# A change to a kernel

A Trainium2 kernel in raw Bass. Each change is traced through the code before it is run; then its result is given, and at the end why.

## The inputs

From the reference program:

~~~python
kernel_name = 'mk_adaln_ffn_d1_seqx_r2_9d275b'
~~~

The reference program's inputs, by name, type and shape:

~~~text
x: float32 [16, 512, 512]
fside_16xSxS_0: float32 [16, 512, 512]
cond_64: float32 [16, 64]
mask_BxS_bk0: bool [16, 512]
L0_cond_g_in: float32 [512]
L0_cond_null_attn_bias: float32 [16]
L0_cond_Wq: float32 [512, 1024]
L0_cond_Wkv: float32 [512, 128]
L0_cond_Wo: float32 [1024, 512]
L0_cond_g_out: float32 [512]
L0_ffn_norm_weight: float32 [512]
L0_ffn_router_weight: float32 [16, 512]
L0_ffn_router_bias: float32 [16]
L0_ffn_fc1_weight: float32 [16, 2048, 512]
L0_ffn_fc1_bias: float32 [16, 2048]
L0_ffn_fc2_weight: float32 [16, 512, 2048]
L0_ffn_fc2_bias: float32 [16, 512]
~~~

## The kernel

This version passes the check below. Parts that the changes do not touch are left out, as marked.

~~~python
from contextlib import ExitStack
import concourse.bass as bass
import concourse.mybir as mybir
from concourse.alu_op_type import AluOpType as ALU
F32 = mybir.dt.float32
F32R = mybir.dt.float32r
BF16 = mybir.dt.bfloat16
I32 = mybir.dt.int32
U32 = mybir.dt.uint32
U8 = mybir.dt.uint8
I16 = mybir.dt.int16
U16 = mybir.dt.uint16
# ... lines 13 to 37 left out
CLEARED = 54
ATTEND_SIGNALS = {
    "k_in": 1, "q_in": 1, "xn_out": 1, "bias_in": 4, "weight_out": 1, "weight_in": 1, "k_half": 1, "k_stats": 1,
    "k_rooted": 1, "k_root": 1, "k_scale": 1, "k_normed": 1, "q_half": 1, "q_stats": 1, "q_rooted": 1, "q_root": 1,
    "q_scale": 1, "q_normed": 1, "o_half": 1, "o_stats": 1, "o_rooted": 1, "o_root": 1, "o_scale": 1,
    "y_normed": 1, "kx_turned": 1, "kx_hi_done": 1, "kx_done": 1, "qx_turned": 1, "qx_hi_done": 1, "qx_done": 1,
    "kv_ready": 1, "kv_kept": 1, "k_turned": 1, "kT_hi_done": 1, "kT_done": 1, "v_hi_done": 1, "v_done": 1,
    "q_ready": 2, "q_kept": 2, "q_turned": 2, "qT_hi_done": 2, "qT_done": 2, "null_ready": 1, "null_summed": 1,
    "max_begun": 1, "hide_ready": 1, "bias_ready": 4, "scored": 4, "biased": 4, "tile_max": 4, "max_found": 1,
# ... lines 47 to 70 left out
def make_lists(nc, ctx, io, keep):
    with ExitStack() as scope:
        def sb(name, shape, dt=F32):
            return scope.enter_context(nc.sbuf_tensor("lists_" + name, shape, dt))
        def sem(name):
            return ctx.enter_context(nc.semaphore("lists_" + name))
# ... lines 77 to 90 left out
        with nc.Block() as block:
            @block.sync
            def _(sp):
# ... lines 94 to 98 left out
                for group in keep["signals"].values():
# ... lines 100 to 123 left out
                pool.memset(keep["logits"][:, :, :], 0.0).then_inc(ident_done, 1)
                pool.wait_ge(ident_done, 6)
            @block.scalar
            def _(act):
                act.wait_ge(mask_in, 16)
                nc.scalar.activation(keep["hidden"][:, 0:NT, :], mask8[:, :].rearrange("p (t j) -> p t j", j=P),
                                     ACT.Copy, bias=MASKED, scale=-MASKED).then_inc(hidden_done, 1)
                act.wait_ge(gain_in, 16)
                act.wait_ge(raw_in[0], 16)
                for k in range(KD):
                    nc.scalar.activation(keep["wkv_hi"][:, k, :], keep["wkv_raw"][:, k, :], ACT.Copy, scale=g_col[:, k:k + 1])\
                        .then_inc(keep["hi_done"], 1)
                act.wait_ge(raw_in[1], 32)
                for k in range(KD // 2):
                    nc.scalar.activation(keep["wq_hi"][:, k, :], keep["wq_raw"][0][:, k, :], ACT.Copy, scale=g_col[:, k:k + 1])\
                        .then_inc(keep["hi_done"], 1)
                act.wait_ge(hidden_done, 1)
                act.wait_ge(keep["hi_done"], KD + KD // 2)
            @block.vector
            def _(dve):
                step = Count(dve, keep["setup_step"])
                step.inc(nc.vector.memset(zero[:, :], 0.0))
                step.step(nc.vector.memset(tri[:, :, :], 1.0))
                for q in range(QT - 1):
                    step.inc(nc.vector.memset(tri[:, q, q + 1:QT], 0.0))
                has = keep["has_key"]
                seen4 = seen[:, :].rearrange("p (b q) -> p b q", q=QT)
                has4 = has[:, :].rearrange("p (b q) -> p b q", q=QT)
                dve.wait_ge(mask_in, 16)
                words = mask8[:, :].bitcast(I32).rearrange("p (t j) -> p t j", j=P // 4)
                step.step(nc.vector.tensor_reduce(has[:, :], words, AX_X, ALU.max))
                step.step(nc.vector.tensor_scalar(has[:, :], has[:, :], 0.0, None, ALU.is_gt))
                step.step(nc.vector.tensor_copy(seen4[:, :, 0], has4[:, :, 0]))
                for q in range(1, QT):
                    step.step(nc.vector.tensor_tensor(seen4[:, :, q], seen4[:, :, q - 1], has4[:, :, q], ALU.max))
                pair5 = seen_pair.rearrange("p (b q) k -> p b q k", q=QT)
                for q in range(QT):
                    step.step(nc.vector.tensor_tensor(pair5[:, :, q, :], has4,
                                                      tri[:, q, :].unsqueeze(1).to_broadcast([P, B, QT]), ALU.mult))
                step.inc(nc.vector.tensor_scalar(keep["unseen"][:, :], seen[:, :], -1.0, 1.0, ALU.mult, ALU.add))
                step.step(nc.vector.tensor_tensor_scan(rank_k, pairs, zero[:, :], 0.0, ALU.add, ALU.add))
                ranks = rank_k.rearrange("p (t k) -> p t k", k=QT)
                step.step(nc.vector.tensor_reduce(begin[:, :], seen_pair, AX_X, ALU.add))
                step.step(nc.vector.tensor_tensor(begin[:, :], ranks[:, :, QT - 1], begin[:, :], ALU.subtract))
                step.step(nc.vector.tensor_tensor(carry.rearrange("p (t k) -> p t k", k=QT), ranks,
                                                  spread(begin[:, :], [P, NT, QT]), ALU.subtract))
                step.step(nc.vector.tensor_scalar(carry, carry, 1.0, None, ALU.is_gt))
                dve.wait_ge(iotas_done, 4)
                dve.wait_ge(slots_done, 1)
                step.step(nc.vector.tensor_scalar(diag, diag, 0.0, None, ALU.is_equal))
                name_pairs(nc, step, keep, 0, slot[:, 0:1], hit_k[:, :])
                step.step(nc.vector.tensor_scalar(keep["kl_f"][:, 0, 7:8], rank_k[:, NT * QT - 1:NT * QT], 1.0 - DEPTH, 1.0,
                                                  ALU.add, ALU.max))
                step.step(nc.vector.tensor_copy(keep["kl_i"][:, 0, :], keep["kl_f"][:, 0, :]))
                step.inc(nc.vector.tensor_copy(keep["hit"][:, 0:1], slot[:, 1:2]))
                step.inc(nc.vector.memset(keep["hidden"][:, NT, :], MASKED))
                step.wait()
                keep["steps"] = step.n
def name_pairs(nc, step, keep, a, slot, hit_k):
    kl, hit = keep["kl_f"], keep["hit"]
    step.step(nc.vector.scalar_tensor_tensor(hit_k, keep["rank_k"], slot, keep["pairs"], ALU.is_equal, ALU.mult))
    for c, column in ((0, "key_tile"), (2, "bias_tile"), (3, "off_diag"), (4, "query_tile"), (6, "carry")):
        step.step(nc.vector.scalar_tensor_tensor(keep["junk"], hit_k, 1.0, keep[column], ALU.mult, ALU.mult,
                                                 accum_out=kl[:, a, c:c + 1]))
    step.step(nc.vector.memset(kl[:, a, 7:8], 0.0))
    step.step(nc.vector.tensor_reduce(hit[:, 1:2], hit_k, AX_X, ALU.max))
    step.step(nc.vector.tensor_scalar(hit[:, 1:2], hit[:, 1:2], -float(NONE), float(NONE), ALU.mult, ALU.add))
    for c in (0, 4):
        step.step(nc.vector.tensor_tensor(kl[:, a, c + 1:c + 2], hit[:, 1:2], kl[:, a, c:c + 1], ALU.add))
def fill(engine, keep, piece):
    rows = N // PIECES
    engine.dma_start(keep["xn_dram"][piece * rows:(piece + 1) * rows, :].rearrange("(p n) d -> p (n d)", p=P),
                     f32(keep["wq_hi"][:, 0:KD // 2, :]).rearrange("p k n -> p (k n)")).then_inc(keep["xn_filled"], 16)
def matmul3(nc, out, left, right, first, last):
    (lh, ll), (rh, rl) = left, right
    nc.tensor.matmul(out, lh, rh, start=first, stop=False)
    nc.tensor.matmul(out, lh, rl, start=False, stop=False)
    return nc.tensor.matmul(out, ll, rh, start=False, stop=last)
def attend(nc, ctx, io, keep):
    with ExitStack() as scope:
# ... lines 204 to 210 stand in the diff
            return signals[name]
        def flat(ap):
            return ap.rearrange("p a b -> p (a b)")
        k_x, q_x = sb("k_x", [P, D]), sb("q_x", [P, D])
        k_n, q_n = sb("k_n", [P, D]), sb("q_n", [P, D])
        kx_hi, kx_lo = sb("kx_hi", [P, KD, P], F32R), sb("kx_lo", [P, KD, P], F32R)
        qx_hi, qx_lo = sb("qx_hi", [P, KD, P], F32R), sb("qx_lo", [P, KD, P], F32R)
        kkv = sb("kkv", [P, 3 * DH])
        kT_hi, kT_lo = sb("kT_hi", [P, 2, P], F32R), sb("kT_lo", [P, 2, P], F32R)
        v_hi, v_lo = sb("v_hi", [P, 3 * DH], F32R), sb("v_lo", [P, 3 * DH], F32R)
        q = sb("q", [P, H, DH])
        q_null = sb("q_null", [P, H, DH])
        null_dot = sb("null_dot", [P, H])
        qT_hi, qT_lo = sb("qT_hi", [P, KO, P], F32R), sb("qT_lo", [P, KO, P], F32R)
        bias, sc, spread_w = keep["bias"], keep["sc"], keep["spread_w"]
        hide = sb("hide", [P, P])
        pT_hi, pT_lo = sb("pT_hi", [P, H, P], F32R), sb("pT_lo", [P, H, P], F32R)
        neg_max = sb("neg_max", [P, 2, H])
        neg_new, neg_tile = sb("neg_new", [P, H]), sb("neg_tile", [P, H])
        drop, alpha = sb("drop", [P, H]), sb("alpha", [P, H])
        sums, total, kept_sum = sb("sums", [P, H]), sb("total", [P, 2, H]), sb("kept_sum", [P, H])
        weight = sb("weight", [P, 2, 2, KO])
        weight_T = sb("weight_T", [4 * KO, P])
        null_col = sb("null_col", [P, 1])
        state = sb("state", [P, 2, KO, P])
        oT_hi, oT_lo = sb("oT_hi", [P, KO, P], F32R), sb("oT_lo", [P, KO, P], F32R)
        y, xn = keep["rows"][:, 0, :], keep["rows"][:, 1, :]
        y_sq = sb("y_sq", [P, D], BF16)
        xnT = sb("xnT", [P, KD, P])
        k_st, k_mv, k_r, k_b = sb("k_st", [P, 6]), sb("k_mv", [P, 2]), sb("k_r", [P, 1]), sb("k_b", [P, 1])
        q_st, q_mv, q_r, q_b = sb("q_st", [P, 6]), sb("q_mv", [P, 2]), sb("q_r", [P, 1]), sb("q_b", [P, 1])
        o_st, o_mv, o_r, o_b = sb("o_st", [P, 6]), sb("o_mv", [P, 2]), sb("o_r", [P, 1]), sb("o_b", [P, 1])
        y_ms, y_r = sb("y_ms", [P, 1]), sb("y_r", [P, 1])
        bank = [scope.enter_context(nc.psum_tensor(f"attend_bank{n}", [P, 512], F32)) for n in range(8)]
        b_qx, b_kx, b_kv, b_kT = bank[5], bank[4], bank[0], bank[0]
        b_q, b_qT = (bank[6], bank[5]), (bank[6], bank[3])
        b_s = bank[0], bank[0], bank[7], bank[5]
        b_pT = bank[7], bank[2], bank[1], bank[3]
        b_pv = bank[2], bank[6]
        b_o, b_w, b_xnT, b_lg = bank[4], bank[5], bank[7], bank[1]
        k_in, q_in, xn_out = sem("k_in"), sem("q_in"), sem("xn_out")
        bias_in = sems("bias_in", 4)
        weight_out, weight_in = sem("weight_out"), sem("weight_in")
        k_half, k_stats, k_rooted, k_root, k_scale, k_normed = (
            sem(n) for n in ("k_half", "k_stats", "k_rooted", "k_root", "k_scale", "k_normed"))
        q_half, q_stats, q_rooted, q_root, q_scale, q_normed = (
            sem(n) for n in ("q_half", "q_stats", "q_rooted", "q_root", "q_scale", "q_normed"))
        o_half, o_stats, o_rooted, o_root, o_scale, y_normed = (
            sem(n) for n in ("o_half", "o_stats", "o_rooted", "o_root", "o_scale", "y_normed"))
        kx_turned, kx_hi_done, kx_done = sem("kx_turned"), sem("kx_hi_done"), sem("kx_done")
        qx_turned, qx_hi_done, qx_done = sem("qx_turned"), sem("qx_hi_done"), sem("qx_done")
        kv_ready, kv_kept, k_turned, kT_hi_done, kT_done, v_hi_done, v_done = (
            sem(n) for n in ("kv_ready", "kv_kept", "k_turned", "kT_hi_done", "kT_done", "v_hi_done", "v_done"))
        q_ready, q_kept, q_turned, qT_hi_done, qT_done = (
            sems(n, 2) for n in ("q_ready", "q_kept", "q_turned", "qT_hi_done", "qT_done"))
        null_ready, null_summed, max_begun = sem("null_ready"), sem("null_summed"), sem("max_begun")
        hide_ready = sem("hide_ready")
        bias_ready, scored, biased, tile_max = (
            sems(n, 4) for n in ("bias_ready", "scored", "biased", "tile_max"))
        max_found, max_ready, max_kept, alpha_ready = (
            sem(n) for n in ("max_found", "max_ready", "max_kept", "alpha_ready"))
        probs_ready, pT_turned, pT_hi_done, pT_done = (
            sems(n, 4) for n in ("probs_ready", "pT_turned", "pT_hi_done", "pT_done"))
        sum_kept, sum_ready, inv_ready, weight_ready, weight_turned, weight_copied = (
            sem(n) for n in ("sum_kept", "sum_ready", "inv_ready", "weight_ready", "weight_turned", "weight_copied"))
        pv_ready, pv_scaled, old_scaled, o_ready, oT_hi_done, oT_done = (
            sems(n, 2) for n in ("pv_ready", "pv_scaled", "old_scaled", "o_ready", "oT_hi_done", "oT_done"))
        proj_ready, y_ready, y_squared, y_rooted, y_root = (
            sem(n) for n in ("proj_ready", "y_ready", "y_squared", "y_rooted", "y_root"))
        xn_ready, xn_turned, xnT_copied, logit_ready, logits_kept = (
            sem(n) for n in ("xn_ready", "xn_turned", "xnT_copied", "logit_ready", "logits_kept"))
        wo_in, wo_hi_done, wo_done = sem("wo_in"), sem("wo_hi_done"), sem("wo_done")
        elsewhere = sem("elsewhere")
        null_in, begun, passed = sem("null_in"), sem("begun"), sem("passed")
        lists_out, kl_in = sem("lists_out"), sem("kl_in")
        CONSTANTS = 9
        ident, half = keep["ident"], keep["half"]
        wo_raw = spread_w[:, :, :, :].rearrange("p w g q -> p (w g q)").rearrange("p (k d) -> p k d", d=D)
        def half_wo(a):
            return slice(a * KO // 2, (a + 1) * KO // 2)
# ... lines 291 to 306 left out
        def is_last(edge, on, o):
            return edge and on(o) and not on(o + 1)
        def out_bank(edge, on, o):
            if is_last(edge, on, o):
# ... lines 311 to 320 left out
        with nc.Block() as block:
            @block.sync
            def _(sp):
                def load_key(n):
                    at = number(sp, n, 0, NT - 1)
                    free(sp, k_normed, n)
                    sp.dma_start(k_x[:, :], io["x"][bass.ds(at * P, P), :]).then_inc(k_in, 16)
                def load_query(n):
                    at = number(sp, n, 4, NT - 1)
                    free(sp, q_normed, n)
                    sp.dma_start(q_x[:, :], io["x"][bass.ds(at * P, P), :]).then_inc(q_in, 16)
                def load_bias(n, c):
                    at = number(sp, n, 2, QT * QT - 1)
                    free(sp, biased[c], n)
                    sp.dma_start(bias[:, c * GH:(c + 1) * GH, :],
                                 io["bias"][bass.ds(at * P, P), c * GH * P:(c + 1) * GH * P]
                                 .rearrange("p (h j) -> p h j", h=GH)).then_inc(bias_in[c], 16)
                def weights_out(n):
                    sp.wait_ge(weight_in, n * 32 + 1)
                    alone(sp, passed)
                    done(sp, weight_copied, n)
                    alone(sp, passed)
                    sp.dma_start(keep["weight_dram"], weight_T[:, :]).then_inc(weight_out, 16)
                def load_wo(a):
                    if a == 1:
                        sp.wait_ge(wo_done, 2)
                    sp.dma_start(wo_raw, io["wo"][:, half_wo(a), :]).then_inc(wo_in, 16)
                def weights_in(n, last):
                    to = weights_of(last)
                    if isinstance(n, int) and n == 0:
                        sp.wait_ge(wo_done, 3)
                    sp.wait_ge(weight_out, n * 16 + 17)
                    alone(sp, passed)
                    if last:
                        for c in range(NG):
                            done(sp, biased[c], n)
                            alone(sp, passed)
                    else:
                        free(sp, o_ready[0], n)
                        alone(sp, passed)
                        free(sp, o_ready[1], n)
                    for t in range(2):
                        sp.dma_start(to[t * DH:(t + 1) * DH, :, :, :].rearrange("p w g q -> p (w g q)"),
                                     keep["weight_dram"][t * 2 * KO:(t + 1) * 2 * KO, :]
                                     .rearrange("(o r) q -> o (r q)", o=1).to_broadcast([DH, 2 * KO * P]))\
                            .then_inc(weight_in, 16)
                def store(n):
                    at = number(sp, n, 5, NT)
                    done(sp, xn_ready, n)
                    sp.wait_ge(keep["xn_filled"], 16 * PIECES)
                    sp.dma_start(keep["xn_dram"][bass.ds(at * P, P), :], xn).then_inc(xn_out, 16)
                def load_constants():
                    sp.dma_start(keep["null_k"][:, :], io["null_k"].to_broadcast([P, DH])).then_inc(keep["const_in"], 16)
                    for name in ("g_out", "norm_w"):
                        sp.dma_start(keep[name][:, :], io[name].to_broadcast([P, D])).then_inc(keep["const_in"], 16)
                    sp.dma_start(keep["null_bias"][:, :], io["null_bias"].to_broadcast([P, H])).then_inc(keep["const_in"], 16)
                    sp.dma_start(keep["router_b"][:, :], io["router_b"].to_broadcast([P, E])).then_inc(keep["const_in"], 16)
                    sp.dma_start(keep["router_wT"][:, :, :], io["router_wT"]).then_inc(keep["const_in"], 16)
                def share_list():
                    sp.wait_ge(keep["lists_done"], 1)
                    sp.dma_start(keep["kl_dram"].rearrange("(a p) c -> p a c", p=P), keep["kl_i"][:, :, :]).then_inc(lists_out, 16)
                    sp.wait_ge(lists_out, 17)
                    sp.dma_start(keep["kl"][:, :], keep["kl_dram"].rearrange("(o p) c -> o (p c)", o=1)).then_inc(kl_in, 16)
                def turn(j, on, upto, edge):
                    if edge and on(0) and j == 2:
                        sp.wait_ge(keep["lo_done"], 2 * KD)
                    if on(-2):
                        load_bias(j - 2, 0)
                    if on(0):
                        load_query(j)
                    if on(-4):
                        weights_in(j - 4, is_last(edge, on, -4))
                    if on(0):
                        load_key(j)
                    if edge and on(0) and j == 0:
                        sp.dma_start(null_col[:, :], io["null_v"]).then_inc(null_in, 16)
                        load_constants()
                        share_list()
                    if edge and on(0) and j < 2:
                        load_wo(j)
                    if on(-2):
# ... lines 402 to 407 stand in the diff
                        load_bias(j - 2, 1)
                    if on(-3):
                        weights_out(j - 3)
                turns(sp, turn)
                sp.wait_ge(xn_out, (full_turns(sp) + DEPTH) * 16 + 1)
                alone(sp, passed)
            @block.gpsimd
            def _(pool):
                def root(n, variance, scale, out, ready, steps, signal):
                    done(pool, ready, n)
                    alone(pool, passed)
                    nc.gpsimd.tensor_scalar(out, variance, scale, EPS, ALU.mult, ALU.add).then_inc(steps, 1)
                    done(pool, steps, n)
                    nc.gpsimd.tensor_tensor(out, out, half[:, :], ALU.pow).then_inc(signal, 1)
                def shift(n, out, mean, r, ready, signal):
                    done(pool, ready, n)
                    alone(pool, passed)
                    nc.gpsimd.tensor_scalar(out, mean, r, -1.0, ALU.mult, ALU.mult).then_inc(signal, 1)
                def key_root(n):
                    free(pool, k_normed, n)
                    root(n, k_mv[:, 1:2], 1.0, k_r[:, :], k_stats, k_rooted, k_root)
                    shift(n, k_b[:, :], k_mv[:, 0:1], k_r[:, :], k_root, k_scale)
                def query_root(n):
                    free(pool, q_normed, n)
                    root(n, q_mv[:, 1:2], 1.0, q_r[:, :], q_stats, q_rooted, q_root)
                    shift(n, q_b[:, :], q_mv[:, 0:1], q_r[:, :], q_root, q_scale)
                def out_root(n):
                    free(pool, y_normed, n)
                    root(n, o_mv[:, 1:2], 1.0, o_r[:, :], o_stats, o_rooted, o_root)
                    shift(n, o_b[:, :], o_mv[:, 0:1], o_r[:, :], o_root, o_scale)
                def rms_root(n):
                    free(pool, xn_ready, n)
                    root(n, y_ms[:, :], 1.0 / D, y_r[:, :], y_squared, y_rooted, y_root)
                def gain(n):
                    done(pool, y_normed, n)
                    nc.gpsimd.tensor_tensor(y, y, keep["g_out"][:, :], ALU.mult).then_inc(y_ready, 1)
                def mask_tile(n):
                    kt = number(pool, n, 1, NT)
                    dg = number(pool, n, 3, 1)
                    for c in range(NG):
                        free(pool, bias_ready[c], n)
                    nc.gpsimd.tensor_tensor(hide[:, :], flat(keep["hidden"][:, bass.ds(kt, 1), :]),
                                            flat(keep["causal"][:, bass.ds(dg, 1), :]), ALU.add).then_inc(hide_ready, 1)
                def mask_bias(n, c):
                    g = slice(c * GH, (c + 1) * GH)
                    pool.wait_ge(bias_in[c], n * 16 + 17)
                    done(pool, hide_ready, n)
                    nc.gpsimd.tensor_tensor(bias[:, g, :], bias[:, g, :],
                                            hide[:, :].unsqueeze(1).to_broadcast([P, GH, P]),
                                            ALU.add).then_inc(bias_ready[c], 1)
                def null_products(n):
                    done(pool, q_kept[0], n)
                    done(pool, q_kept[1], n)
                    free(pool, null_summed, n)
                    nc.gpsimd.tensor_tensor(q_null[:, :, :], q[:, :, :],
                                            keep["null_k"][:, :].unsqueeze(1).to_broadcast([P, H, DH]),
                                            ALU.mult).then_inc(null_ready, 1)
                def scale_old(n, b):
                    g = slice(b * 4, (b + 1) * 4)
                    carry = number(pool, n, 6, 1)
                    pool.wait_ge(weight_in, n * 32 + 33)
                    free(pool, o_ready[b], n)
                    nc.gpsimd.tensor_tensor(spread_w[:, 0, g, :],
                                            state[:, bass.ds(carry, 1), g, :].rearrange("p o g t -> p (o g) t"),
                                            spread_w[:, 0, g, :], ALU.mult).then_inc(old_scaled[b], 1)
                def add_new(n, b):
                    g = slice(b * 4, (b + 1) * 4)
                    done(pool, old_scaled[b], n)
                    done(pool, pv_scaled[b], n)
                    free(pool, oT_done[b], n)
                    nc.gpsimd.tensor_tensor(state[:, 1, g, :], spread_w[:, 0, g, :], spread_w[:, 1, g, :],
                                            ALU.add).then_inc(o_ready[b], 1)
                def new_sums(n, carry):
                    done(pool, alpha_ready, n)
                    free(pool, weight_ready, n)
                    free(pool, sum_ready, n)
                    nc.gpsimd.tensor_tensor(kept_sum[:, :], alpha[:, :], flat(total[:, bass.ds(carry, 1), :]), ALU.mult)\
                        .then_inc(sum_kept, 1)
                    for c in range(NG):
                        done(pool, probs_ready[c], n)
                    free(pool, inv_ready, n)
                    done(pool, sum_kept, n)
                    nc.gpsimd.tensor_tensor(total[:, 1, :], kept_sum[:, :], sums[:, :], ALU.add).then_inc(sum_ready, 1)
                def new_weight(n):
                    new = weight[:, :, :, :].rearrange("p t w g -> p w g t")
                    done(pool, inv_ready, n)
                    free(pool, weight_turned, n)
# ... lines 495 to 507 left out
                def turn(j, on, upto, edge):
# ... lines 509 to 512 left out
                    if on(-5) and not is_last(edge, on, -5):
# ... lines 514 to 516 left out
                    if on(-5) and not is_last(edge, on, -5):
# ... lines 518 to 522 left out
                    if on(-5) and not is_last(edge, on, -5):
# ... lines 524 to 540 left out
                    if on(-6) and not is_last(edge, on, -6):
# ... lines 542 to 544 left out
                    if on(-4) and not is_last(edge, on, -4):
# ... lines 546 to 550 left out
            def _(act):
# ... lines 552 to 606 left out
                def weights(n):
                    act.wait_ge(weight_out, n * 16 + 1)
# ... lines 609 to 613 left out
                def out_norm(n, source):
                    free(act, xn_ready, n)
                    normed(n, y, source[:, :], o_r[:, :], o_b[:, :], o_scale, y_normed)
# ... lines 617 to 634 left out
                def turn(j, on, upto, edge):
# ... lines 636 to 653 left out
                    if is_last(edge, on, -3):
# ... lines 655 to 659 left out
                    if on(-3) and not is_last(edge, on, -3):
# ... lines 661 to 695 left out
            def _(dve):
# ... lines 697 to 712 left out
                def out_stats(n, source):
                    done(dve, proj_ready, n)
                    free(dve, o_scale, n)
                    stats(n, source[:, :], o_st, o_mv, o_half, o_stats)
# ... lines 717 to 738 left out
                def add_bias(n, c):
# ... lines 740 to 743 left out
                    nc.vector.scalar_tensor_tensor(flat(sc[:, g, :]), b_s[c][:, :], SCALE, flat(bias[:, g, :]),
                                                   ALU.mult, ALU.add).then_inc(biased[c], 1)
                def highest(n, c):
                    g = slice(c * GH, (c + 1) * GH)
                    done(dve, biased[c], n)
# ... lines 749 to 774 left out
                def scale_new(n, b, last):
                    g = slice(b * 4, (b + 1) * 4)
                    scaled = flat(weights_of(last)[:, 1, g, :])
                    dve.wait_ge(weight_in, n * 32 + 33)
# ... lines 779 to 790 left out
                def last_gain(n):
                    done(dve, y_normed, n)
# ... lines 793 to 796 left out
                def out_rows(n):
                    done(dve, y_root, n)
                    free(dve, xn_turned, n)
                    dve.wait_ge(xn_out, n * 16 + 1)
# ... lines 801 to 834 left out
                def turn(j, on, upto, edge):
# ... lines 836 to 841 left out
                    if is_last(edge, on, -4):
# ... lines 843 to 849 left out
                    if is_last(edge, on, -5):
                        logits_elsewhere(j - 8)
                        at = number(dve, j - 7, 5, NT)
                    if on(-4):
                        scale_new(j - 4, 0, is_last(edge, on, -4))
                    if is_last(edge, on, -4):
# ... lines 856 to 860 left out
                    if on(-4):
                        scale_new(j - 4, 1, is_last(edge, on, -4))
                    if is_last(edge, on, -4):
# ... lines 864 to 909 left out
                    if is_last(edge, on, -6):
# ... lines 911 to 915 left out
                    if on(-7) and not is_last(edge, on, -5):
# ... lines 917 to 923 left out
            def _(pe):
# ... lines 925 to 1002 left out
                def turn(j, on, upto, edge):
                    if on(-2):
                        if edge:
                            pe.wait_ge(biased[0], upto(-3))
                            pe.wait_ge(biased[1], upto(-3))
# ... lines 1008 to 1010 left out
                    if on(-2):
                        if edge:
                            pe.wait_ge(biased[3], upto(-3))
# ... lines 1014 to 1022 left out
                    if on(-2):
                        if edge:
                            pe.wait_ge(biased[2], upto(-3))
# ... lines 1026 to 1028 left out
                    if on(-2):
                        if edge:
                            pe.wait_ge(biased[1], upto(-3))
                            pe.wait_ge(kv_kept, upto(-2))
                            pe.wait_ge(kT_done, upto(-2))
                        pe.wait_ge(biased[0], upto(-2))
                        scores(j - 2, 1)
                    if on(0):
# ... lines 1037 to 1040 left out
                        pe.wait_ge(biased[3], upto(-2))
# ... lines 1042 to 1050 left out
                    if is_last(edge, on, -5):
                        keep_going(13, bank[0])
                    if on(-5) and not is_last(edge, on, -3):
                        if edge and not is_last(edge, on, -5):
                            pe.wait_ge(y_normed, upto(-7) if is_last(edge, on, -4) else upto(-6))
                        pe.wait_ge(kx_done, upto(-1))
                        project(j - 5, out_bank(edge, on, -5))
                    if is_last(edge, on, -6):
# ... lines 1059 to 1064 left out
                    if on(-1):
                        if edge:
                            pe.wait_ge(kv_kept, upto(-2))
                            pe.wait_ge(kT_done, upto(-2))
                            pe.wait_ge(biased[0], upto(-2))
                        pe.wait_ge(biased[1], upto(-2))
# ... lines 1071 to 1082 left out
                    if on(0):
                        if edge:
                            pe.wait_ge(q_kept[1], upto(-1))
                            pe.wait_ge(weight_copied, upto(-3))
                            pe.wait_ge(biased[3], upto(-2))
                        pe.wait_ge(qx_done, upto(0))
                        queries(j, 1)
                    if on(-6):
# ... lines 1091 to 1093 left out
                        pe.wait_ge(biased[2], upto(-2))
                        if is_last(edge, on, -6):
# ... lines 1096 to 1102 left out
                    if on(0):
                        if edge:
                            pe.wait_ge(kx_done, upto(-1))
                        pe.wait_ge(y_normed, upto(-5))
# ... lines 1107 to 1112 left out
                    if is_last(edge, on, -2):
                        pe.wait_ge(biased[0], upto(-2))
                        pe.wait_ge(biased[1], upto(-2))
# ... lines 1116 to 1121 left out
                    if on(-1):
                        if edge:
                            pe.wait_ge(kT_done, upto(-2))
                            pe.wait_ge(biased[0], upto(-2))
                            pe.wait_ge(biased[1], upto(-2))
                        pe.wait_ge(kv_kept, upto(-1))
                        keys_turned(j - 1)
                    if on(-2):
                        if edge:
                            pe.wait_ge(pT_done[0], upto(-3))
                            pe.wait_ge(biased[2], upto(-2))
# ... lines 1133 to 1140 left out
                    if on(-2):
                        if edge:
                            pe.wait_ge(weight_copied, upto(-3))
                            pe.wait_ge(biased[3], upto(-2))
# ... lines 1145 to 1147 left out
                    if is_last(edge, on, -2):
                        project(j - 4, bank[0], range(5, KO))
                turns(pe, turn)
        with nc.Block() as block:
            @block.sync
            def _(sp):
                for s in cleared[0::5]:
                    sp.sem_clear(s)
            @block.gpsimd
            def _(pool):
                for s in cleared[1::5]:
                    pool.sem_clear(s)
            @block.scalar
            def _(act):
                for s in cleared[2::5]:
                    act.sem_clear(s)
            @block.vector
            def _(dve):
                for s in cleared[3::5]:
                    dve.sem_clear(s)
            @block.tensor
            def _(pe):
                for s in cleared[4::5]:
                    pe.sem_clear(s)
def route_and_experts(nc, ctx, io, keep):
# ... lines 1173 to 1189 left out
    with ExitStack() as scope:
        scope.enter_context(nc.allow_low_precision(reason="counts are whole numbers up to 1024"))
        def sb(name, shape, dt=F32):
            return scope.enter_context(nc.sbuf_tensor("experts_" + name, shape, dt))
        def sem(name):
            return ctx.enter_context(nc.semaphore("experts_" + name))
        def bank(name):
            return scope.enter_context(nc.psum_tensor("experts_" + name, [P, 512], F32))
# ... lines 1198 to 1271 left out
        same_i, same, before = p1_copy[:, 0:P].bitcast(I32), p1_copy[:, P:2 * P], p5_copy[:, 0:P]
# ... lines 1273 to 2220 left out
def program(nc, io):
    ctx = ExitStack()
    with ctx:
        def sb(name, shape, dt=F32):
            return ctx.enter_context(nc.sbuf_tensor(name, shape, dt))
        keep = {
# ... lines 2227 to 2229 left out
            "xn_filled": ctx.enter_context(nc.semaphore("xn_filled")),
# ... lines 2231 to 2235 left out
        with ExitStack() as scope:
            def sa(name, shape, dt=F32):
                return scope.enter_context(nc.sbuf_tensor(name, shape, dt))
            keep |= {
# ... lines 2240 to 2254 left out
                "hi_done": scope.enter_context(nc.semaphore("hi_done")),
                "lo_done": scope.enter_context(nc.semaphore("lo_done")),
                "lists_done": scope.enter_context(nc.semaphore("lists_done")),
                "const_in": scope.enter_context(nc.semaphore("const_in")),
                "consts_ready": scope.enter_context(nc.semaphore("consts_ready")),
                "setup_step": scope.enter_context(nc.semaphore("setup_step")),
                "raw_in": [scope.enter_context(nc.semaphore(n)) for n in ("wkv_in", "wq_in")],
# ... lines 2262 to 2269 left out
            keep["signals"] = {}
            for at, (name, n) in enumerate(ATTEND_SIGNALS.items()):
                holder = scope if at < CLEARED else ctx
                keep["signals"][name] = [holder.enter_context(nc.semaphore(f"attend_{name}{k}")) for k in range(n)]
# ... lines 2274 to 2316 left out
~~~

## The check

Each version is built for the chip and then run in the instruction-level simulator with its race detector on. The run must end, and the outputs must be finite and agree with the reference within bounds. A version can fail by a data race, a semaphore race, a deadlock, NaN or inf, wrong values, a read of memory that it has not written, or a refusal by the build. The simulator fills memory that was never written with NaN and refuses most reads of bytes that still belong to an earlier tile.

## Change 1, to the kernel above

~~~diff
--- before.py
+++ after.py
@@ -204,7 +204,9 @@
         def sb(name, shape, dt=F32):
             return scope.enter_context(nc.sbuf_tensor("attend_" + name, shape, dt))
         signals = keep["signals"]
-        cleared = [s for name in list(ATTEND_SIGNALS)[:CLEARED] for s in signals[name]]
+        late = ("xn_out", "weight_out", "weight_in", "o_half", "o_stats", "o_rooted", "o_root", "o_scale", "y_normed")
+        cleared = [s for name in late for s in signals[name]]
+        cleared_ahead = [s for name in list(ATTEND_SIGNALS)[:CLEARED] if name not in late for s in signals[name]]
         def sem(name):
             return signals[name][0]
         def sems(name, n):
@@ -402,6 +404,9 @@
                         load_bias(j - 2, 3)
                     if on(-7):
                         store(j - 7)
+                    if is_last(edge, on, -6):
+                        for s in cleared_ahead:
+                            sp.sem_clear(s)
                     if on(-2):
                         load_bias(j - 2, 2)
                     if on(-2):
~~~

### Trace

1. Hunk 1 splits the semaphores that the end block clears. `cleared` keeps the nine `late` names. `cleared_ahead` takes every other name among the first `CLEARED` = 54. Hunk 2 has `sp` clear `cleared_ahead` inside its `turn`, when `is_last(edge, on, -6)` holds, after `store(j - 7)`. No buffer, bank or shape changes.

2. Which names are in `cleared_ahead`? Counting the printed rows of `ATTEND_SIGNALS` gives 8, 16, 23, 30 and 37. The row `q_ready` to `null_summed` reaches 44, and `max_begun` to `max_found` reaches 51. Three more names are in unprinted rows. So `kx_done`, `kv_kept`, `bias_ready` and all four `biased` are certainly in it. `xn_ready`, `pT_done` and `weight_copied` do not appear in the printed rows.

3. Are any semaphores lost or cleared twice? All nine `late` names are within the first 30, so the two lists together make the old set. The end block takes `cleared[0::5]` to `cleared[4::5]`, which covers nine names of one semaphore each. That closes coverage.

4. When does the clear run? Let L be the last pair index. `is_last(edge, on, -6)` needs `on(-6)` and not `on(-5)`, so j = L + 6. In that turn `on(-2)`, `on(-3)`, `on(-4)` and `on(0)` are false. `sp` therefore runs only `store(L - 1)` and then the clears. The store waits for `done(sp, xn_ready, L - 1)` and `xn_filled`. The DMA issue itself waits for nothing further.

5. Does `sp` itself still need one of the names? Its remaining work is `store(L)` at j = L + 7, which uses `xn_ready` and `xn_filled`, and the last wait on `xn_out`. `xn_out` is in `late`. This side closes.

6. Are the increments of `biased` finished? `weights_in(L, True)` at j = L + 4 runs `done(sp, biased[c], n)` for every c, earlier on the same engine. All the increments up to L are thus ordered before the clear. `k_in`, `q_in` and `bias_in` feed these chains and are also behind it.

7. Are all waits on the other engines behind it? Some are. `mask_bias`, `new_sums` and the score waits precede `weight_ready` and `weight_copied` for L, which `sp` observed through `weights_out(L)` at L + 3. On pe, later waits remain. In turn L + 5, `if on(-5) and not is_last(edge, on, -3)` holds, so `pe.wait_ge(kx_done, upto(-1))` stands before `project(L, ...)`. In turn L + 6, `if on(-6)` holds and `pe.wait_ge(biased[2], upto(-2))` stands before the transposition work.

8. Does `xn_ready` for L - 1 put pe's wait of turn L + 6 before the clear? That value comes from the chain of `project(L - 1)`, made in pe's turn L + 4, then `y_normed`, `y_ready`, `y_root` and `out_rows(L - 1)`. Nothing in this chain starts from pe's turn L + 6. The bodies of dve around lines 836 to 923 are left out, but pe's block at `on(-6)` appears to turn rows of `xn`, and such work for L - 1 belongs to pe's turn L + 5, after `xn_ready` for L - 1. On that reading pe reaches `biased[2]` in L + 6 only after the event that frees `sp`. The guard protects bank 7, where `b_s[2]` and `b_xnT` coincide.

9. Could the end-of-block barrier cover it? Previously the clears sat in a second `nc.Block()`, after every engine had finished the first. The new clear is within the first block, and no line printed makes pe signal `sp` between `store(L - 1)` and `sem_clear`. The engines run independent instruction streams and meet only through semaphores, as the Trainium skill's architecture overview states.

10. What follows? `upto(-2)` counts finished pairs, so it is positive at L + 6. If pe passes first, the value is cleared later with no ordering. If the clear comes first, pe waits for a count that nobody will raise, as all `biased` increments are over. The pair is an unordered clear and wait in any schedule; a hang is one of its two results. The `kx_done` wait of L + 5 may be exposed too, but the dve order that would decide it is left out.

11. Weighing: the clear list's coverage and `sp`'s own uses hold. The wait on `biased[2]` at turn L + 6 is unordered with `sp.sem_clear`. The race detector is expected to meet this as a semaphore race. A deadlock is the second candidate, should the clear land first and the simulator only stop. A pass would need an ordering in unprinted lines.

Verdict before the run: it fails with a semaphore race (chance of passing: 13 in 100).

### Result

The version failed with a semaphore race.

~~~text
SemaphoreRace: SP (I-1609) clears semaphore 138:attend_kx_done0 from 18 to 0 and is not ordered after PE (I-7337)'s wait for it >= 18, which this update can make false again: on hardware the wait may pass before that, after it, or never.
~~~

## Trying a fix

Steps 7 and 10 found this: the message's PE wait for `attend_kx_done0` >= 18 is likely turn L + 5's `kx_done` guard, unordered with SP's clear from 18 to 0. `xn_turned` for L likely follows that wait and turn L + 6's `biased[2]` wait; SP should clear after it.

~~~diff
--- before.py
+++ after.py
@@ -405,5 +405,7 @@
                     if on(-7):
                         store(j - 7)
-                    if is_last(edge, on, -6):
+                    if is_last(edge, on, -7):
+                        done(sp, xn_turned, j - 7)
+                        alone(sp, passed)
                         for s in cleared_ahead:
                             sp.sem_clear(s)
~~~

Once `xn_turned` for L has been seen, pe has likely passed both `kx_done` and `biased[2]`, and `xn_ready` for L carries the other engines' chains. No engine printed waits for `sp` after the last store, so the new wait should not close a cycle. The risks are a left-out pe wait behind the turning and a final increment outside these chains; they are smaller than the gain. Chance of passing: 66 in 100.

The patched version passed the check.

The run confirms that SP's clears are ordered after every wait they could falsify in the checked schedule; it was not run on a chip. The patch cures the fault, and gives up one turn of lead: the clears now follow `store(L)` and `xn_turned` for L. Where pe signals `xn_turned`, and that `biased[2]` precedes it, was guessed from left-out lines. Whether `alone(sp, passed)` is needed, no run tested.

## Why change 1 failed

The deciding rule is the message's: a clear must be ordered after every wait it can make false again. Before the change these clears stood in the second `nc.Block()`, which starts only after every engine has finished the first, so no wait of the first block could meet them. A chip can be harmed: a late PE would find 0 with no further increments coming, and hang (not run).

The trace in hindsight. Steps 4, 7 and 9 decided it: SP clears after `store(L - 1)`, PE still has waits, and the clear left the second Block. Step 11 ranked another pair first: its "unordered with `sp.sem_clear`" meant `biased[2]`, while the message names `attend_kx_done0`, cleared earlier in the list. The name counts 8, 16, 23, 30, 37, 44 and 51 recount correctly. Step 8 guessed the `on(-6)` work, and step 10 left the dve order open; the message settles that `kx_done` is unordered. In the patched version neither wait is reported; that `biased[2]` would also have raced is likely, not run.

To carry over. When semaphore clears move ahead of a block's closing barrier, list each engine's last wait on every cleared name, and the last increment of it, and find the event the clearing engine observes after them. A store of pair L - 1 does not cover waits made for pair L.
